# A change to a kernel

A Trainium2 kernel in raw Bass. Each change is traced through the code before it is run; then its result is given, and at the end why.

## The inputs

The reference program's inputs, by name, type and shape:

~~~text
x: float32 [2, 512, 256]
ctx_768: float32 [2, 1024, 192]
L0_attn_w1: float32 [256, 256]
L0_attn_b1: float32 [256]
L0_attn_ww: float32 [496, 256]
L0_attn_bw: float32 [496]
L0_attn_w2: float32 [256, 256]
L0_attn_b2: float32 [256]
L0_attn_gamma: float32 [256]
L0_attn_beta: float32 [256]
L0_xattn_g_x: float32 [256]
L0_xattn_b_x: float32 [256]
L0_xattn_g_c: float32 [192]
L0_xattn_b_c: float32 [192]
L0_xattn_Wq: float32 [256, 1024]
L0_xattn_Wk: float32 [192, 1024]
L0_xattn_Wv: float32 [192, 1024]
L0_xattn_Wo: float32 [1024, 256]
L0_ffn_bn_gamma: float32 [256]
L0_ffn_bn_beta: float32 [256]
L0_ffn_w_q: float32 [2048, 256]
L0_ffn_keys_p: float32 [8, 64, 2, 128]
L0_ffn_down: float32 [16384, 256]
L0_ffn_up: float32 [16384, 256]
L1_attn_w_ln_z: float32 [256, 256]
L1_attn_b_ln_z: float32 [256]
L1_attn_w_dt: float32 [256, 256]
L1_attn_b_dt: float32 [256]
L1_attn_w_y: float32 [256, 256]
L1_attn_b_y: float32 [256]
L1_attn_w_yact: float32 [256, 256]
L1_attn_b_yact: float32 [256]
L1_attn_h0: float32 [256]
L1_attn_w_fc: float32 [1024, 256]
L1_attn_b_fc: float32 [1024]
L1_attn_w_fcact: float32 [1024, 256]
L1_attn_b_fcact: float32 [1024]
L1_attn_w_out: float32 [256, 1024]
L1_attn_b_out: float32 [256]
L1_attn_g_sio: float32 [256]
L1_attn_g_ffn: float32 [256]
L1_xattn_q_w: float32 [256, 256]
L1_xattn_q_b: float32 [256]
L1_xattn_kv_w: float32 [192, 512]
L1_xattn_kv_b: float32 [512]
L1_xattn_proj_w: float32 [256, 256]
L1_xattn_proj_b: float32 [256]
L1_ffn_n1_w: float32 [256]
L1_ffn_n2_w: float32 [256]
L1_ffn_wq: float32 [256, 256]
L1_ffn_wk: float32 [256, 256]
L1_ffn_wv: float32 [256, 256]
L1_ffn_wo: float32 [256, 256]
L1_ffn_qn_w: float32 [16]
L1_ffn_kn_w: float32 [16]
L1_ffn_gate_w: float32 [4, 256]
L1_ffn_e0_up: float32 [512, 256]
L1_ffn_e0_down: float32 [256, 512]
L1_ffn_e1_w1: float32 [512, 256]
L1_ffn_e1_w2: float32 [512, 256]
L1_ffn_e1_down: float32 [256, 512]
L1_ffn_e2_l1: float32 [512, 256]
L1_ffn_e2_l2: float32 [512, 512]
L1_ffn_e2_l3: float32 [512, 512]
L1_ffn_e2_l4: float32 [256, 512]
L1_ffn_e3_down: float32 [256, 256]
L1_ffn_e3_up: float32 [512, 256]
L1_ffn_e3_out: float32 [256, 512]
~~~

## The kernel

This version passes the check below. Parts that the changes do not touch are left out, as marked.

~~~python
from contextlib import ExitStack
import concourse.bass as bass
import numpy as np
from concourse import mybir
from concourse.alu_op_type import AluOpType as ALU
ACT = mybir.ActivationFunctionType
AX = mybir.AxisListType
F32 = mybir.dt.float32
U32 = mybir.dt.uint32
P = 128
BATCH, SEQ, DIM = 2, 512, 256
TOKENS = BATCH * SEQ
TILES = TOKENS // P
SEQ_TILES = SEQ // P
DC = DIM // P
# ... lines 16 to 18 left out
BANK = 512
HEADS = 16
TAPS = 31
PK_HEADS, PK_DIM, PK_KEYS, TOP = 8, 128, 64, 8
EXPERTS = PK_KEYS * PK_KEYS
PICKS = PK_HEADS * TOP
FF, HID, GATES = 1024, 512, 4
# ... lines 26 to 29 left out
    def sb(self, name, shape, dtype=F32):
        return self.ctx.enter_context(self.nc.sbuf_tensor(f"{self.stage}_{name}", shape, dtype))
    def sem(self, name):
        return self.nc.alloc_semaphore(f"{self.stage}_{name}")
class Psum:
    def __init__(self, tensor):
        self.all = tensor
        self.banks = [tensor[:, n * BANK:(n + 1) * BANK] for n in range(8)]
        self.norm_sems = {}
def hold(dve, semaphore, value, scratch):
    dve.wait_ge(semaphore, value)
    dve.memset(scratch, 0.0)
class Counted:
    def __init__(self, semaphore):
        self.semaphore, self.base = semaphore, 0
    def wait(self, engine, value):
        engine.wait_ge(self.semaphore, self.base + value)
    def used(self, increments):
        self.base += increments
class Chain:
    def __init__(self, engine, semaphore, turn=0, per_turn=0):
        self.engine, self.semaphore, self.count = engine, semaphore, 0
        self.turn, self.per_turn = turn, per_turn
    def link(self, instruction, scratch=None):
        self.count += 1
        instruction.then_inc(self.semaphore, 1)
        value = self.turn * self.per_turn + self.count
        if scratch is not None:
            hold(self.engine, self.semaphore, value, scratch)
        else:
            self.engine.wait_ge(self.semaphore, value)
    def end(self):
        assert self.count == self.per_turn, (self.count, self.per_turn)
def load_row(eng, dst, row, semaphore):
    eng.dma_start(dst, row.partition_broadcast(P)).then_inc(semaphore, 16)
# ... lines 65 to 68 left out
def constants(nc, names):
    ident = names.sb("ident", [P, P])
    made = names.sem("ident_steps")
    with nc.Block() as block:
        @block.gpsimd
        def _(pool):
            chain = Chain(pool, made)
            chain.link(pool.memset(ident[:], 0.0))
            chain.link(pool.affine_select(out=ident[:], in_=ident[:], compare_op=ALU.not_equal, fill=1.0,
                                          base=0, pattern=[[-1, P]], channel_multiplier=1))
    return ident
NORM_SEMS = ("steps", "variance_ready", "root_ready", "rows_ready", "turned", "bank_read")
def norm(nc, stage, psum, ident, src, width, eps, centre=True, out_tok=None, out_feat=None,
         kw=P, gain=None, shift=None, loads=None, loaded=None, src_in=None):
    bank = psum.banks
# ... lines 84 to 86 left out
    with ExitStack() as ctx:
# ... lines 88 to 95 left out
        dve_steps, variance_ready, root_ready, rows_ready, turned, bank_read = (
            psum.norm_sems[n] for n in NORM_SEMS)
        groups = [(g, c) for g in range(tiles // per_bank) for c in range(chunks)]
        with nc.Block() as block:
# ... lines 100 to 104 left out
            def _(dve):
                chain = Chain(dve, dve_steps.semaphore, dve_steps.base, 1)
# ... lines 107 to 114 left out
                if centre:
                    dve.tensor_scalar(spread[:], moments[:, :, 1], eps, None, ALU.add).then_inc(variance_ready.semaphore, 1)
                else:
                    chain.link(dve.tensor_tensor(power[:], moments[:, :, 0], moments[:, :, 0], ALU.mult))
                    dve.scalar_tensor_tensor(out=spread[:], in0=moments[:, :, 1], scalar=eps, in1=power[:],
                                             op0=ALU.add, op1=ALU.add).then_inc(variance_ready.semaphore, 1)
                root_ready.wait(dve, 1)
                chain.link(dve.reciprocal(rstd[:], root[:]))
                for t in range(tiles):
                    if centre:
                        dve.tensor_scalar(normed[:, t, :], src[:, t, :], moments[:, t, 0:1], rstd[:, t:t + 1],
                                          ALU.subtract, ALU.mult).then_inc(rows_ready.semaphore, 1)
                    else:
                        dve.tensor_scalar(normed[:, t, :], src[:, t, :], rstd[:, t:t + 1], None,
                                          ALU.mult).then_inc(rows_ready.semaphore, 1)
# ... lines 130 to 148 left out
            if out_feat is not None:
                @block.tensor
                def _(pe):
                    for n, (g, c) in enumerate(groups):
                        if n >= 2:
                            bank_read.wait(pe, n - 1)
                        for k in range(per_bank):
                            t = g * per_bank + k
                            rows_ready.wait(pe, t + 1)
# ... lines 158 to 167 left out
def dynamic_conv(nc, dram, psum, ident, x):
    bank = psum.banks
    with ExitStack() as ctx:
        names = Names(nc, ctx, "conv")
        y = names.sb("y", [P, TILES, DIM])
        yt = names.sb("yt", [P, DC, TOKENS])
# ... lines 174 to 213 left out
        with nc.Block() as block:
            @block.tensor
            def _(pe):
                pe.wait_ge(weights_in, 16 * 8)
                for t in range(TILES):
                    pair = t // 2
                    if t % 2 == 0 and pair >= 2:
                        pe.wait_ge(h_ready, pair - 1)
# ... lines 222 to 253 left out
                for t in range(TILES):
                    pair = t // 2
                    pe.wait_ge(convt_ready, 2 * (t // 4) + 2)
                    if t % 2 == 0 and pair >= 2:
                        pe.wait_ge(mixed_ready, pair - 1)
# ... lines 259 to 264 left out
            def _(act):
                for n in range(DC * 2):
                    g, c = n // DC, n % DC
                    act.wait_ge(h_turned, n + 1)
                    act.activation(ht[:, c, g * BANK:(g + 1) * BANK], bank[2 + n % 2][:], ACT.Copy).then_inc(ht_ready, 1)
# ... lines 270 to 278 left out
            def _(dve):
                chain = Chain(dve, dve_steps)
                dve.wait_ge(weights_in, 16 * 8)
                for pair in range(TILES // 2):
                    dve.wait_ge(h_made, pair + 1)
                    dve.tensor_tensor(h[:, 2 * pair:2 * pair + 2, :], by_tile(bank[pair % 2]), over_tiles(b1, 2),
                                      ALU.add).then_inc(h_ready, 1)
# ... lines 286 to 309 left out
                def weight(t, k):
                    return taps[:, t, k, :].unsqueeze(2).to_broadcast([P, HEADS, DIM // HEADS])
                for t in range(TILES):
# ... lines 313 to 315 left out
                    else:
                        j = t - SEQ_TILES
                        chain.link(dve.tensor_tensor(by_head(older[:, j, :]), by_head(h[:, j, :]), weight(t, 0), ALU.mult))
                        dve.tensor_tensor(conv[:, t, :], conv[:, t, :], older[:, j, :], ALU.add).then_inc(conv_ready, 1)
                for pair in range(TILES // 2):
                    both = slice(2 * pair, 2 * pair + 2)
                    dve.wait_ge(out_made, pair + 1)
                    chain.link(dve.tensor_tensor(mixed[:, both, :], by_tile(bank[pair % 2]), over_tiles(b2, 2), ALU.add))
                    dve.tensor_tensor(mixed[:, both, :], mixed[:, both, :], y[:, both, :], ALU.add).then_inc(mixed_ready, 1)
        norm(nc, "conv_out", psum, ident, mixed, DIM, 1e-5, out_tok=conv)
        with nc.Block() as block:
            @block.vector
            def _(dve):
                steps = Chain(dve, names.sem("residual_steps"))
# ... lines 330 to 332 left out
class Attention:
    def __init__(self, nc, names, psum, ident, acc, heads, groups, keys, causal=False, add_from=0):
        self.bank, self.ident, self.acc = psum.banks, ident, acc
# ... lines 336 to 372 left out
        self.added = names.sem("added")
        self.dve_steps = names.sem("dve_steps")
        self.wo_in = names.sem("wo_in")
        self.primer = names.sb("primer", [P, 1])
# ... lines 377 to 390 left out
    def tensor(self, pe, turn, fill):
# ... lines 392 to 403 left out
        for s in range(n_steps + 5):
# ... lines 405 to 434 left out
            if s >= 5 and (s - 5) % SEQ_TILES == 0 and (s - 5) // SEQ_TILES < n_units:
                unit = (s - 5) // SEQ_TILES
                b, head = divmod(unit, self.heads)
                done = (unit + 1) * SEQ_TILES
                pe.wait_ge(self.taken_a, turn * n_steps + done)
                if not self.causal:
                    pe.wait_ge(self.taken_b, turn * n_steps + done)
                if head == 0:
                    if b > 0:
                        pe.wait_ge(self.added, turn * 2 * BATCH + 2 * b)
# ... lines 445 to 447 left out
                for k in range(self.key_tiles):
                    q0 = k * P if self.causal else 0
                    last = pe.matmul(self.bank[6][rows, q0:SEQ], self.v[:, b * self.key_tiles + k, rows],
                                     self.turned[:, unit % 2, k, q0:SEQ], start=k == 0, stop=k == self.key_tiles - 1,
                                     skip_group_check=True)
# ... lines 453 to 470 left out
    def take_chunk(self, eng, copy, j, done):
# ... lines 472 to 481 left out
        last.then_inc(done, 1)
# ... lines 483 to 516 left out
    def vector(self, dve, turn, copy):
        n_steps = self.steps
        chain = Chain(dve, self.dve_steps, turn, BATCH + (n_steps if self.causal else 0))
# ... lines 520 to 522 left out
        for s in range(n_steps + 5):
# ... lines 524 to 549 left out
            if s >= 6 and (s - 6) % period == ends:
# ... lines 551 to 553 left out
                dve.tensor_tensor(self.out_t[:], self.bank[6][:], self.scale_t[:], ALU.mult).then_inc(self.out_ready, 1)
# ... lines 555 to 558 left out
    def add_products(self, dve, turn, b):
        lo = self.add_from
        for half in range(2):
            tiles = slice(b * SEQ_TILES + 2 * half, b * SEQ_TILES + 2 * half + 2)
            dve.wait_ge(self.projected, turn * 2 * BATCH + 2 * b + half + 1)
            dve.tensor_tensor(self.acc[:, tiles, lo:], self.acc[:, tiles, lo:],
                              by_tile(self.bank[7 - half])[:, :, lo:], ALU.add).then_inc(self.added, 1)
def cross_attention(nc, dram, psum, ident, x):
    head_dim, heads = 64, 2
    groups = HEADS // heads
    with ExitStack() as ctx:
# ... lines 570 to 592 left out
        core = Attention(nc, names, psum, ident, x, heads, groups, KEYS)
        core.finish_chunks(("v", n) for n in range(BATCH * KEYS // BANK))
        n_chunks = len(core.chunks)
        def fill(pe, turn, kind, n, dst):
            if (kind, n) == ("q", 0):
                pe.wait_ge(qkv_in, turn * 48 + 48)
            if kind == "q":
                for c in range(DC):
                    last = pe.matmul(dst[:], wq[:, c, :], zt[:, c, n * BANK:(n + 1) * BANK], start=c == 0, stop=c == DC - 1)
            elif kind == "k":
                for c in range(2):
                    last = pe.matmul(dst[:], wk[:, c, :], ct[:, c, n * BANK:(n + 1) * BANK], start=c == 0, stop=c == 1)
# ... lines 605 to 611 left out
        with nc.Block() as block:
            @block.gpsimd
            def _(pool):
                for head in range(heads):
                    pool.memset(core.qm[:, head, :], 0.0).then_inc(core.zeroed, 1)
                pool.memset(core.primer[:], 0.0).then_inc(core.exped, 1)
            @block.sync
            def _(sync):
# ... lines 620 to 627 left out
                with sync.Fori(1, groups) as turn:
# ... lines 629 to 633 left out
            def _(pe):
                with pe.Fori(0, groups) as turn:
                    core.tensor(pe, turn, fill)
            @block.scalar
            def _(act):
# ... lines 639 to 641 left out
                with act.Fori(0, groups) as turn:
                    core.scalar(act, turn, copy)
            @block.vector
            def _(dve):
                def copy(dst, src, kind, rows):
                    if kind == "q":
                        return dve.tensor_scalar(dst, src, head_dim ** -0.5, None, ALU.mult)
                    return dve.tensor_copy(dst, src)
                dve.wait_ge(core.zeroed, heads)
                with dve.Fori(0, groups) as turn:
                    core.vector(dve, turn, copy)
def product_key_experts(nc, dram, psum, ident, x):
    bank = psum.banks
    sides = 2 * PK_HEADS
    slots = EXPERTS // P
    cols = 16
    blocks = P // 2 // cols
    with ExitStack() as ctx:
        names = Names(nc, ctx, "picks")
        yt = names.sb("yt", [P, DC, TOKENS])
        down = names.sb("down", [P, DC, EXPERTS])
        up = names.sb("up", [P, slots, DIM])
        chosen = names.sb("chosen", [P, TILES + 1, 3, P // 2])
        gates = names.sb("gates", [P, slots, SEQ])
        made, gelued = names.sem("made"), names.sem("gelued")
        iota_side = names.sb("iota_side", [P, PK_KEYS])
        wq_in, keys_in, bn_in = names.sem("wq_in"), names.sem("keys_in"), names.sem("bn_in")
        down_in, up_in = names.sem("down_in"), names.sem("up_in")
        with ExitStack() as early:
            inner = Names(nc, early, "picks_early")
            xnt = inner.sb("xnt", [P, DC, TOKENS])
            fused = inner.sb("fused", [P, DC, sides * PK_KEYS])
            with ExitStack() as earliest:
                first = Names(nc, earliest, "picks_first")
                wq = first.sb("wq", [P, sides, DIM])
                keys = first.sb("keys", [P, sides, PK_KEYS])
                gamma, beta = first.sb("gamma", [P, DC]), first.sb("beta", [P, DC])
                def loads(sync):
                    sync.dma_start(wq[:], dram["L0_ffn_w_q"]).then_inc(wq_in, 16)
                    sync.dma_start(keys[:], dram["L0_ffn_keys_p"]).then_inc(keys_in, 16)
                    sync.dma_start(gamma[:], dram["L0_ffn_bn_gamma"]).then_inc(bn_in, 16)
                    sync.dma_start(beta[:], dram["L0_ffn_bn_beta"]).then_inc(bn_in, 16)
                    sync.dma_start(down[:], dram["L0_ffn_down"]).then_inc(down_in, 16)
                    sync.dma_start(up[:], dram["L0_ffn_up"]).then_inc(up_in, 16)
                norm(nc, "picks_norm", psum, ident, x, DIM, 1e-5, out_feat=yt, loads=loads)
                batch_norm_and_keys(nc, first, bank, yt, xnt, fused, wq, keys, gamma, beta,
# ... lines 688 to 783 stand in the diff
                        dve.tensor_tensor(rows, rows, bank[tile][:, 0:DIM], ALU.add).then_inc(added, 1)
def batch_norm_and_keys(nc, names, bank, yt, xnt, fused, wq, keys, gamma, beta, wq_in, keys_in, bn_in, iota_side):
    sides = 2 * PK_HEADS
    stats = names.sb("bn_stats", [P, DC, TOKENS // BANK, 6])
    moments = names.sb("bn_moments", [P, DC, 2])
    spread = names.sb("bn_spread", [P, DC])
    root = names.sb("bn_root", [P, DC])
    gain = names.sb("bn_gain", [P, DC])
    shift = names.sb("bn_shift", [P, DC])
    dve_steps = names.sem("bn_steps")
    spread_ready, root_ready = names.sem("bn_spread_ready"), names.sem("bn_root_ready")
    fused_made = names.sem("fused_made")
    with nc.Block() as block:
        @block.gpsimd
        def _(pool):
            pool.iota(iota_side[:], pattern=[[1, PK_KEYS]], base=0, channel_multiplier=0,
                      allow_small_or_imprecise_dtypes=True)
        @block.tensor
        def _(pe):
            pe.wait_ge(wq_in, 16)
            pe.wait_ge(keys_in, 16)
            for c in range(DC):
                for side in range(sides):
                    n, k = divmod(c * sides + side, 8)
                    last = pe.matmul(bank[n][:, k * PK_KEYS:(k + 1) * PK_KEYS], wq[:, side, c * P:(c + 1) * P],
                                     keys[:, side, :], start=True, stop=True)
# ... lines 810 to 812 left out
        def _(act):
            act.wait_ge(spread_ready, 1)
            act.activation(root[:], spread[:], ACT.Sqrt).then_inc(root_ready, 1)
            for n in range(DC * sides // 8):
                c, part = divmod(n, sides // 8)
                act.wait_ge(fused_made, n + 1)
                act.activation(fused[:, c, part * BANK:(part + 1) * BANK], bank[n], ACT.Copy)
        @block.vector
        def _(dve):
            chain = Chain(dve, dve_steps)
            for c in range(DC):
                for n in range(TOKENS // BANK):
                    last = dve.bn_stats(stats[:, c, n, :], yt[:, c, n * BANK:(n + 1) * BANK])
# ... lines 826 to 829 left out
            dve.tensor_scalar(spread[:], moments[:, :, 1], 1e-5, None, ALU.add).then_inc(spread_ready, 1)
# ... lines 831 to 833 left out
            chain.link(dve.tensor_tensor(gain[:], gain[:], gamma[:], ALU.mult))
            chain.link(dve.tensor_tensor(shift[:], moments[:, :, 0], gain[:], ALU.mult))
            chain.link(dve.tensor_tensor(shift[:], beta[:], shift[:], ALU.subtract))
            for c in range(DC):
                dve.tensor_scalar(xnt[:, c, :], yt[:, c, :], gain[:, c:c + 1], shift[:, c:c + 1], ALU.mult, ALU.add)
def pick(nc, names, psum, ident, xnt, fused, chosen, iota_side, yt, down, gates, down_in, made, gelued):
    bank = psum.banks
    pairs = [psum.all[:, 2 * n * BANK:2 * (n + 1) * BANK] for n in range(2)]
    sides, H = 2 * PK_HEADS, PK_HEADS
    scores = names.sb("scores", [P, 2, sides, PK_KEYS])
# ... lines 844 to 857 left out
    turns = TILES // 2
    some = EXPERTS // P // TILES
    with nc.Block() as block:
        @block.scalar
        def _(act):
# ... lines 863 to 871 left out
            for tile in range(TILES):
                u = tile % 2
                for m in range(tile * some, tile * some + some):
                    act.wait_ge(made, m + 1)
                    act.activation(gates[:, m, :], bank[6 + m % 2], ACT.Gelu).then_inc(gelued, 1)
# ... lines 877 to 879 left out
                for half in range(2):
                    r = slice(64 * half, 64 * half + 64)
                    last = act.activation(
                        chosen[r, tile, :, :],
# ... lines 884 to 887 left out
            act.activation(chosen[:, 0:TILES, 2, :], chosen[:, 0:TILES, 2, :], ACT.Sigmoid)
        @block.tensor
        def _(pe):
            def score(tile):
# ... lines 892 to 894 left out
                for part in range(2):
                    for c in range(DC):
                        last = pe.matmul(bank[2 * u + part], xnt[:, c, tile * P:(tile + 1) * P],
                                         fused[:, c, part * BANK:(part + 1) * BANK], start=c == 0, stop=c == DC - 1)
# ... lines 899 to 902 left out
            for tile in range(TILES):
                u = tile % 2
                for m in range(tile * some, tile * some + some):
                    if m >= 2:
                        pe.wait_ge(gelued, m - 1)
                    for c in range(DC):
                        last = pe.matmul(bank[6 + m % 2], down[:, c, m * P:(m + 1) * P], yt[:, c, 0:BANK],
                                         start=c == 0, stop=c == DC - 1)
                    last.then_inc(made, 1)
# ... lines 912 to 969 left out
def gated_scan(nc, dram, psum, ident, x):
    bank = psum.banks
    with ExitStack() as ctx:
# ... lines 973 to 982 left out
        with ExitStack() as early:
# ... lines 984 to 995 left out
            made, acted, negated = inner.sem("made"), inner.sem("acted"), inner.sem("negated")
            scanned, y_made, gated_ready = inner.sem("scanned"), inner.sem("y_made"), inner.sem("gated_ready")
            turned, added, dve_steps = inner.sem("turned"), inner.sem("added"), inner.sem("dve_steps")
# ... lines 999 to 1013 left out
            with nc.Block() as block:
                @block.tensor
                def _(pe):
                    pe.wait_ge(square_in, 16 * 9)
                    n = 0
                    for k in ("ln_z", "dt", "yact"):
                        for m, b in spots:
# ... lines 1021 to 1025 left out
                            last.then_inc(made, 1)
# ... lines 1027 to 1041 left out
                def _(act):
                    act.wait_ge(negated, 1)
                    n = 0
                    for m, b in spots:
                        act.wait_ge(made, n + 1)
# ... lines 1047 to 1049 left out
                    for m, b in spots:
                        act.wait_ge(made, n + 1)
# ... lines 1052 to 1056 left out
                    for m, b in spots:
                        act.wait_ge(made, n + 1)
# ... lines 1059 to 1062 left out
                def _(dve):
                    chain = Chain(dve, dve_steps)
                    dve.wait_ge(square_in, 16 * 9)
                    dve.tensor_scalar(minus_dt[:], bias["dt"][:], -1.0, None, ALU.mult).then_inc(negated, 1)
                    for n, (m, b) in enumerate(spots):
# ... lines 1068 to 1070 left out
                        dve.tensor_tensor_scan(h[:, m, part], keep[:, m, part], open_z[:, m, part], h0[:, m:m + 1],
                                               ALU.mult, ALU.add).then_inc(scanned, 1)
                    for n, (m, b) in enumerate(spots):
# ... lines 1074 to 1076 left out
                        dve.scalar_tensor_tensor(out=gated[:, m, part], in0=bank[4 + n], scalar=bias["y"][:, m:m + 1],
                                                 in1=act_y[:, m, part], op0=ALU.add, op1=ALU.mult).then_inc(gated_ready, 1)
                    for pair in range(TILES // 2):
                        both = slice(2 * pair, 2 * pair + 2)
                        dve.wait_ge(turned, pair + 1)
                        dve.tensor_tensor(y[:, both, :], y[:, both, :], by_tile(bank[pair]), ALU.add).then_inc(added, 1)
# ... lines 1083 to 1087 left out
        made, multiplied, out_made, stored = (names.sem(n) for n in ("ff_made", "ff_multiplied", "ff_out_made", "ff_stored"))
        steps = names.sem("ff_steps")
        jobs = [(b, f) for b in range(BATCH) for f in range(FF // P)]
        with nc.Block() as block:
            @block.tensor
            def _(pe):
                pe.wait_ge(ff_in, 16 * 5)
                for n, (b, f) in enumerate(jobs):
# ... lines 1096 to 1107 left out
                    last.then_inc(made, 1)
# ... lines 1109 to 1125 left out
            def _(dve):
# ... lines 1127 to 1130 left out
                for n, (b, f) in enumerate(jobs):
                    dve.wait_ge(acted, n + 1)
                    dve.wait_ge(made, n + 1)
                    dve.scalar_tensor_tensor(out=hidden[:, f, b * BANK:(b + 1) * BANK], in0=bank[2 + n % 2],
                                             scalar=b_ff[:, 0, f:f + 1], in1=act_h[:, n % 2, :], op0=ALU.add,
                                             op1=ALU.mult).then_inc(multiplied, 1)
                for pair in range(TILES // 2):
                    both = slice(2 * pair, 2 * pair + 2)
                    dve.wait_ge(out_made, pair + 1)
                    dve.tensor_tensor(x[:, both, :], x[:, both, :], by_tile(bank[4 + pair]), ALU.add).then_inc(stored, 1)
QUAD = 4
HEAD = DIM // HEADS
def quad_attention(nc, names, psum, ident, acc, q, k, v, wo_dram, keys, causal=False, add_from=0):
# ... lines 1144 to 1146 left out
    core = Attention(nc, names, psum, ident, acc, QUAD, groups, keys, causal=causal, add_from=add_from)
# ... lines 1148 to 1153 left out
    core.v_ready = v_packed
# ... lines 1155 to 1161 left out
    with nc.Block() as block:
        @block.gpsimd
        def _(pool):
            chain = Chain(pool, pool_steps)
            if causal:
# ... lines 1167 to 1169 left out
                chain.link(pool.affine_select(out=mask[:], in_=mask[:], compare_op=ALU.is_ge, fill=-3e38, base=0,
                                              pattern=[[-1, P]], channel_multiplier=1))
# ... lines 1172 to 1175 left out
            pool.memset(core.primer[:], 0.0).then_inc(core.exped, 1)
            def pack(dst, src, turn, tiles, done):
# ... lines 1178 to 1183 left out
                last.then_inc(done, 1)
# ... lines 1185 to 1221 left out
def small_cross_attention(nc, dram, psum, ident, x):
    bank = psum.banks
    with ExitStack() as ctx:
# ... lines 1225 to 1227 left out
        with ExitStack() as early:
            inner = Names(nc, early, "small_early")
            yt = inner.sb("yt", [P, DC, TOKENS])
# ... lines 1231 to 1242 left out
            with nc.Block() as block:
# ... lines 1244 to 1260 left out
                def _(dve):
                    dve.wait_ge(loaded, 16 * 6)
                    for t in range(CTX_TILES):
                        dve.wait_ge(kv_made, t + 1)
                        dve.tensor_tensor(kv[:, t, :], bank[t % 4], bkv[:], ALU.add).then_inc(kv_ready, 1)
                    for pair in range(TILES // 2):
                        dve.wait_ge(q_made, pair + 1)
                        dve.tensor_tensor(q[:, 2 * pair:2 * pair + 2, :], by_tile(bank[4 + pair]), over_tiles(bq, 2),
                                          ALU.add).then_inc(q_ready, 1)
# ... lines 1270 to 1284 left out
def normed_heads(nc, dram, psum, ident, x, y, qkv, gains, gains_in):
    bank = psum.banks
    with ExitStack() as ctx:
# ... lines 1288 to 1296 left out
        made, taken, power_ready, root_ready, steps = (
            names.sem(n) for n in ("made", "taken", "power_ready", "root_ready", "steps"))
# ... lines 1299 to 1305 left out
        with nc.Block() as block:
            @block.tensor
            def _(pe):
                pe.wait_ge(loaded, 32)
                for t in range(TILES):
# ... lines 1311 to 1317 left out
                    last.then_inc(made, 1)
            @block.scalar
            def _(act):
                for t in range(TILES):
                    act.wait_ge(made, t + 1)
# ... lines 1323 to 1327 left out
            def _(dve):
# ... lines 1329 to 1334 left out
                dve.tensor_scalar(power[:], power[:], 1.0 / HEAD, 1.1920929e-07, ALU.mult, ALU.add).then_inc(power_ready, 1)
# ... lines 1336 to 1348 left out
def mixture(nc, dram, psum, ident, x, y, gains, gains_in):
    bank = psum.banks
    with ExitStack() as ctx:
# ... lines 1352 to 1398 left out
        weights = names.sb("weights", [P, TILES, GATES])
        numbers = names.sb("numbers", [P, GATES])
        gate_made, shifted, exped, steps = (names.sem(n) for n in ("gate_made", "shifted", "exped", "steps"))
        numbered, made = names.sem("numbered"), names.sem("made")
        taken = {"act": names.sem("taken_act"), "dve": names.sem("taken_dve")}
        with nc.Block() as block:
            @block.gpsimd
            def _(pool):
                pool.iota(numbers[:], pattern=[[1, GATES]], base=0, channel_multiplier=0,
                          allow_small_or_imprecise_dtypes=True).then_inc(numbered, 1)
            @block.tensor
            def _(pe):
# ... lines 1411 to 1417 left out
                for n, (name, src, dst, kind, part, m) in enumerate(jobs):
# ... lines 1419 to 1424 left out
                    if kind == "out":
                        for k in range(2):
                            t = part * SEQ_TILES + 2 * m + k
# ... lines 1428 to 1430 left out
                    else:
                        for c in range(chunks):
                            last = pe.matmul(bank[n % 4], w[name][:, c, m * P:(m + 1) * P],
                                             src[:, c, part * BANK:(part + 1) * BANK], start=c == 0, stop=c == chunks - 1)
                    last.then_inc(made, 1)
            @block.scalar
            def _(act):
                act.wait_ge(shifted, 1)
                act.activation(logits[:], logits[:], ACT.Exp).then_inc(exped, 1)
                for n, (name, src, dst, kind, part, m) in enumerate(jobs):
                    if engine_of[n] != "act":
                        continue
                    act.wait_ge(made, n + 1)
                    used = reader(dst, part, n)
                    if used is not None and m == 0:
                        act.wait_ge(made, max(used, n) + 1)
                    act.activation(dst[:, m, part * BANK:(part + 1) * BANK], bank[n % 4],
                                   ACT.Silu if kind == "silu" else ACT.Gelu).then_inc(taken["act"], 1)
            @block.vector
            def _(dve):
                chain = Chain(dve, steps)
# ... lines 1452 to 1456 left out
                dve.tensor_tensor(logits[:], logits[:], top[:].unsqueeze(2).to_broadcast([P, TILES, GATES]),
# ... lines 1458 to 1460 left out
                chain.link(dve.tensor_reduce(total[:], logits[:], AX.X, ALU.add))
                chain.link(dve.reciprocal(total[:], total[:]))
                chain.link(dve.tensor_tensor(probs[:, :, 0:GATES], logits[:],
                                             total[:].unsqueeze(2).to_broadcast([P, TILES, GATES]), ALU.mult))
# ... lines 1465 to 1471 left out
                chain.link(dve.tensor_tensor(total[:], best[:, :, 0], best[:, :, 1], ALU.add))
                chain.link(dve.tensor_scalar(total[:], total[:], 1e-8, None, ALU.add))
                chain.link(dve.reciprocal(total[:], total[:]))
                chain.link(dve.tensor_tensor(share[:], best[:, :, 0:2], total[:].unsqueeze(2).to_broadcast([P, TILES, 2]),
                                             ALU.mult))
                dve.wait_ge(numbered, 1)
                for k in range(2):
                    both = [P, TILES, GATES]
                    chain.link(dve.tensor_tensor(hit[:, k], which_f[:, :, k:k + 1].to_broadcast(both),
                                                 numbers[:].unsqueeze(1).to_broadcast(both), ALU.is_equal))
                    chain.link(dve.tensor_tensor(hit[:, k], hit[:, k], share[:, :, k:k + 1].to_broadcast(both), ALU.mult))
                chain.link(dve.tensor_tensor(weights[:], hit[:, 0], hit[:, 1], ALU.add))
                for n, (name, src, dst, kind, part, m) in enumerate(jobs):
                    if engine_of[n] != "dve":
                        continue
                    dve.wait_ge(made, n + 1)
                    if kind == "times":
                        source = writer(dst, part, n - m)
                        dve.wait_ge(taken["act"], place[source])
                        half = dst[:, m, part * BANK:(part + 1) * BANK]
                        last = dve.tensor_tensor(half, half, bank[n % 4], ALU.mult)
                    else:
                        for k in range(2):
                            t = part * SEQ_TILES + 2 * m + k
                            last = dve.scalar_tensor_tensor(
                                out=y[:, t, MASKED:], in0=bank[n % 4][:, k * DIM + MASKED:(k + 1) * DIM],
                                scalar=weights[:, t, dst:dst + 1], in1=y[:, t, MASKED:], op0=ALU.mult, op1=ALU.add)
                    last.then_inc(taken["dve"], 1)
                dve.wait_ge(taken["dve"], place[-1])
                dve.tensor_tensor(x[:], x[:], y[:], ALU.add)
STAGES = [dynamic_conv, cross_attention, product_key_experts, gated_scan, small_cross_attention, last_block]
START, STOP = 0, 99
def build(nc, dram, out):
    with ExitStack() as ctx:
        names = Names(nc, ctx, "all")
        psum = Psum(ctx.enter_context(nc.psum_tensor("psum", [P, 8 * BANK], F32)))
# ... lines 1508 to 1519 left out
        ident = constants(nc, names)
# ... lines 1521 to 1533 left out
def _chunked(w, kw=P):
    k, n = w.shape
    return np.ascontiguousarray(w.reshape(k // kw, kw, n).transpose(1, 0, 2))
def _by_feature(v, kw=P):
    return np.ascontiguousarray(v.reshape(-1, kw).T)
def _quads(w):
    out = np.zeros((HEADS // QUAD, QUAD, P // QUAD, w.shape[1]), w.dtype)
    out[:, :, :HEAD] = w.reshape(HEADS // QUAD, QUAD, HEAD, w.shape[1])
    return out.reshape(HEADS // QUAD, P, w.shape[1])
def layouts(a):
    out = {"x": a["x"].reshape(TOKENS, DIM)}
    for name in ("w1", "ww", "w2"):
        out[f"L0_attn_{name}"] = _turned(a[f"L0_attn_{name}"])
    for name in ("b1", "bw", "b2", "gamma", "beta"):
        out[f"L0_attn_{name}"] = a[f"L0_attn_{name}"]
    out["ctx"] = a["ctx_768"].reshape(BATCH * KEYS, CTX)
    for name, kw in (("g_x", P), ("b_x", P), ("g_c", CK), ("b_c", CK)):
        out[f"L0_xattn_{name}"] = _by_feature(a[f"L0_xattn_{name}"], kw)
    for name, kw in (("Wq", P), ("Wk", CK), ("Wv", CK)):
        w = a[f"L0_xattn_{name}"]
        out[f"L0_xattn_{name}"] = w.reshape(w.shape[0] // kw, kw, w.shape[1] // P, P).transpose(2, 1, 0, 3)
    out["L0_xattn_Wo"] = a["L0_xattn_Wo"].reshape(-1, P, DIM)
    out["L0_ffn_w_q"] = a["L0_ffn_w_q"].reshape(2 * PK_HEADS, PK_DIM, DIM).transpose(1, 0, 2)
    out["L0_ffn_keys_p"] = a["L0_ffn_keys_p"].transpose(3, 2, 0, 1).reshape(PK_DIM, 2 * PK_HEADS, PK_KEYS)
# ... lines 1558 to 1564 stand in the diff
        out[f"L1_attn_w_{name}"] = _turned(a[f"L1_attn_w_{name}"])
        out[f"L1_attn_b_{name}"] = _by_feature(a[f"L1_attn_b_{name}"])
    for name in ("w_fc", "w_fcact", "w_out"):
        out[f"L1_attn_{name}"] = _turned(a[f"L1_attn_{name}"])
    out["L1_attn_h0"] = _by_feature(a["L1_attn_h0"])
    out["L1_attn_b_out"] = a["L1_attn_b_out"]
    out["L1_attn_gains"] = np.stack([_by_feature(a["L1_attn_g_sio"]), _by_feature(a["L1_attn_g_ffn"])], 1)
    out["L1_attn_b_ff"] = np.stack([_by_feature(a["L1_attn_b_fc"]), _by_feature(a["L1_attn_b_fcact"])], 1)
    out["ctx_t"] = _turned(out["ctx"], CK)
    out["L1_xattn_kv_w"] = _chunked(a["L1_xattn_kv_w"], CK)
    out["L1_xattn_q_w"] = _chunked(a["L1_xattn_q_w"])
    for name in ("kv_b", "q_b", "proj_b"):
        out[f"L1_xattn_{name}"] = a[f"L1_xattn_{name}"]
    out["L1_xattn_proj_w"] = _quads(a["L1_xattn_proj_w"])
    out["L1_ffn_gains"] = np.stack([_by_feature(a["L1_ffn_n1_w"]), _by_feature(a["L1_ffn_n2_w"])], 1)
    out["L1_ffn_wqkv"] = np.concatenate([_turned(a[f"L1_ffn_{name}"]) for name in ("wq", "wk", "wv")], axis=2)
    out["L1_ffn_head_gain"] = np.concatenate([a["L1_ffn_qn_w"], a["L1_ffn_kn_w"]])
    out["L1_ffn_wo"] = _quads(np.ascontiguousarray(a["L1_ffn_wo"].T))
    for name in ("gate_w", "e0_up", "e0_down", "e1_w1", "e1_w2", "e1_down", "e2_l1", "e2_l2", "e2_l3", "e2_l4",
                 "e3_down", "e3_up", "e3_out"):
        out[f"L1_ffn_{name}"] = _turned(a[f"L1_ffn_{name}"])
    return out
def kernel(**inputs):
# ... lines 1588 to 1591 left out
    for name, a in layouts({k: np.asarray(v) for k, v in inputs.items()}).items():
        a = np.ascontiguousarray(a)
        arrays[f"in_{name}"] = a
        dram[name] = nc.dram_tensor(f"in_{name}", a.shape, mybir.dt.from_np(a.dtype), kind="ExternalInput").ap()
# ... lines 1596 to 1598 left out
    return result.results[0]["out_0"].reshape(BATCH, SEQ, DIM)
~~~

## The check

Each version is built for the chip and then run in the instruction-level simulator with its race detector on. The run must end, and the outputs must be finite and agree with the reference within bounds. A version can fail by a data race, a semaphore race, a deadlock, NaN or inf, wrong values, a read of memory that it has not written, or a refusal by the build. The simulator fills memory that was never written with NaN and refuses most reads of bytes that still belong to an earlier tile.

## Change 1, to the kernel above

~~~diff
--- before.py
+++ after.py
@@ -688,96 +688,111 @@
                                     wq_in, keys_in, bn_in, iota_side)
             pick(nc, inner, psum, ident, xnt, fused, chosen, iota_side, yt, down, gates, down_in, made, gelued)
         deep = 4
-        rows_hot = names.sb("rows_hot", [P, deep, cols, PK_KEYS])
-        cols_hot = names.sb("cols_hot", [P, deep, cols, PK_KEYS])
+        row_numbers = names.sb("row_numbers", [P, P])
+        col_numbers = names.sb("col_numbers", [P, 2 * slots])
+        high = names.sb("high", [P, TILES, P // 2])
+        rows_hot = names.sb("rows_hot", [P, deep, cols, P])
+        cols_hot = names.sb("cols_hot", [P, deep, cols, 2 * slots])
+        numbered, placed = names.sem("numbered"), names.sem("placed")
         rows_compared, cols_ready = names.sem("rows_compared"), names.sem("cols_ready")
         rows_ready = names.sem("rows_ready")
         weights_made, weighed = names.sem("weights_made"), names.sem("weighed")
-        summed, added, spare_ready = names.sem("summed"), names.sem("added"), names.sem("spare_ready")
+        summed, added = names.sem("summed"), names.sem("added")
         n_blocks = SEQ_TILES * blocks
-        turns = n_blocks // deep
         assert blocks == deep
         with nc.Block() as block:
             @block.tensor
             def _(pe):
+                def weights(tile):
+                    for u in range(blocks):
+                        block_no = tile * blocks + u
+                        pe.wait_ge(cols_ready, block_no + 1)
+                        pe.wait_ge(rows_ready, block_no + 1)
+                        pe.wait_ge(weighed, block_no + 1)
+                        for k in range(cols):
+                            at = (k % 8) * 2 * slots
+                            last = pe.matmul(bank[4 + 2 * (u % 2) + k // 8][:, at:at + 2 * slots],
+                                             rows_hot[:, u, k, :], cols_hot[:, u, k, :], start=True, stop=True)
+                        last.then_inc(weights_made, 1)
+                def times_up(tile):
+                    pe.wait_ge(weighed, (tile + 1) * blocks + 2)
+                    if tile >= SEQ_TILES:
+                        pe.wait_ge(added, tile - SEQ_TILES + 1)
+                    for m in range(slots):
+                        at = (tile % SEQ_TILES) * P
+                        last = pe.matmul(bank[tile % SEQ_TILES][:, 0:DIM], gates[:, m, at:at + P], up[:, m, :],
+                                         start=m == 0, stop=m == slots - 1)
+                    last.then_inc(summed, 1)
                 pe.wait_ge(up_in, 16)
-                def weigh_and_sum(b):
-                    with pe.Fori(0, turns) as turn:
-                        for u in range(deep):
-                            block_no = b * n_blocks + turn * deep + u
-                            pe.wait_ge(cols_ready, block_no + 1)
-                            pe.wait_ge(weighed, block_no + 1)
-                            pe.wait_ge(rows_ready, block_no + 1)
-                            pe.matmul(bank[4 + 2 * (u % 2)][:, 0:1], ident[:], ident[:, 0:1], start=True, stop=True)
-                            for k in range(cols):
-                                for side in range(2):
-                                    r = slice(64 * side, 64 * side + 64)
-                                    for parity in range(2):
-                                        o = slice(64 * parity, 64 * parity + 64)
-                                        last = pe.matmul(bank[4 + 2 * (u % 2) + side][o, k * slots:(k + 1) * slots],
-                                                         rows_hot[r, u, k, :], cols_hot[r, u, k, parity::2],
-                                                         start=k == 0, stop=k == cols - 1, skip_group_check=True)
-                            last.then_inc(weights_made, 1)
-                    pe.wait_ge(weighed, b * n_blocks + n_blocks + 2)
-                    pe.wait_ge(added, b * SEQ_TILES + 1)
-                    for tile in range(SEQ_TILES):
+                for tile in range(TILES):
+                    weights(tile)
+                    if tile % SEQ_TILES:
+                        times_up(tile - 1)
+                    if tile % SEQ_TILES == SEQ_TILES - 1:
+                        times_up(tile)
+                    if tile == SEQ_TILES - 1:
                         for m in range(slots):
-                            last = pe.matmul(bank[tile][:, 0:DIM], gates[:, m, tile * P:(tile + 1) * P], up[:, m, :],
-                                             start=m == 0, stop=m == slots - 1)
-                        last.then_inc(summed, 1)
-                weigh_and_sum(0)
-                for m in range(slots):
-                    if m >= 4:
-                        pe.wait_ge(gelued, slots + m - 3)
-                    for c in range(DC):
-                        last = pe.matmul(bank[4 + m % 4], down[:, c, m * P:(m + 1) * P],
-                                         yt[:, c, BANK:2 * BANK], start=c == 0, stop=c == DC - 1)
-                    last.then_inc(made, 1)
-                pe.wait_ge(gelued, 2 * slots)
-                weigh_and_sum(1)
+                            if m >= 4:
+                                pe.wait_ge(gelued, slots + m - 3)
+                            for c in range(DC):
+                                last = pe.matmul(bank[4 + m % 4], down[:, c, m * P:(m + 1) * P],
+                                                 yt[:, c, BANK:2 * BANK], start=c == 0, stop=c == DC - 1)
+                            last.then_inc(made, 1)
+                        pe.wait_ge(gelued, 2 * slots)
             @block.scalar
             def _(act):
                 act.wait_ge(summed, SEQ_TILES)
                 for m in range(slots):
                     act.wait_ge(made, slots + m + 1)
                     act.activation(gates[:, m, :], bank[4 + m % 4], ACT.Gelu).then_inc(gelued, 1)
-            numbers = iota_side[:].unsqueeze(1).to_broadcast([P, cols, PK_KEYS])
             @block.gpsimd
             def _(pool):
+                pool.iota(row_numbers[:], pattern=[[1, P]], base=0, channel_multiplier=0,
+                          allow_small_or_imprecise_dtypes=True).then_inc(numbered, 1)
+                for side in range(2):
+                    pool.wait_ge(numbered, side + 1)
+                    pool.iota(col_numbers[side * P // 2:(side + 1) * P // 2, :], pattern=[[1, 2 * slots]],
+                              base=-side * slots, channel_multiplier=0,
+                              allow_small_or_imprecise_dtypes=True).then_inc(numbered, 1)
                 with pool.Fori(0, TILES) as tile:
                     for u in range(deep):
-                        block_no = tile * deep + u
-                        pool.wait_ge(rows_compared, block_no + 1)
-                        weight = chosen[:, tile, 2, u * cols:(u + 1) * cols].unsqueeze(2).to_broadcast([P, cols, PK_KEYS])
+                        pool.wait_ge(rows_compared, tile * deep + u + 1)
+                        weight = chosen[:, tile, 2, u * cols:(u + 1) * cols].unsqueeze(2).to_broadcast([P, cols, P])
                         pool.tensor_tensor(rows_hot[:, u], rows_hot[:, u], weight, ALU.mult).then_inc(rows_ready, 1)
             @block.vector
             def _(dve):
-                primer = names.sb("primer", [P, 4])
+                primer = names.sb("primer", [P, 3])
                 for n in range(2):
                     dve.memset(primer[:, n:n + 1], 0.0).then_inc(weighed, 1)
-                dve.memset(primer[:, 2:3], 0.0).then_inc(added, 1)
-                dve.memset(chosen[:, TILES], 0.0).then_inc(spare_ready, 1)
-                dve.wait_ge(spare_ready, 1)
+                chain = Chain(dve, placed)
+                dve.memset(chosen[:, TILES], 0.0)
+                first, second = chosen[:, 0:TILES, 0, :], chosen[:, 0:TILES, 1, :]
+                chain.link(dve.tensor_scalar(high[:], second, float(slots), float(PK_KEYS), ALU.is_ge, ALU.mult))
+                dve.tensor_tensor(first, first, high[:], ALU.add)
+                chain.link(dve.scalar_tensor_tensor(out=second, in0=high[:], scalar=-slots / PK_KEYS, in1=second,
+                                                    op0=ALU.mult, op1=ALU.add))
+                dve.wait_ge(numbered, 3)
                 def hot(tile, u):
-                    for buffer, row, done in ((rows_hot, 0, rows_compared), (cols_hot, 1, cols_ready)):
-                        picks = chosen[:, tile, row, u * cols:(u + 1) * cols].unsqueeze(2).to_broadcast(
-                            [P, cols, PK_KEYS])
-                        dve.tensor_tensor(buffer[:, u], picks, numbers, ALU.is_equal).then_inc(done, 1)
+                    for buffer, row, numbers, done in ((rows_hot, 0, row_numbers, rows_compared),
+                                                       (cols_hot, 1, col_numbers, cols_ready)):
+                        shape = [P, cols, numbers.shape[1]]
+                        picks = chosen[:, tile, row, u * cols:(u + 1) * cols].unsqueeze(2).to_broadcast(shape)
+                        dve.tensor_tensor(buffer[:, u], picks, numbers[:].unsqueeze(1).to_broadcast(shape),
+                                          ALU.is_equal).then_inc(done, 1)
                 hot(0, 0)
                 hot(0, 1)
                 with dve.Fori(0, BATCH) as b:
-                    hold(dve, gelued, b * slots + slots, primer[:, 3:4])
-                    with dve.Fori(0, turns) as turn:
+                    hold(dve, gelued, b * slots + slots, primer[:, 2:3])
+                    with dve.Fori(0, SEQ_TILES) as turn:
+                        tile = b * SEQ_TILES + turn
                         for u in range(deep):
-                            tile = b * SEQ_TILES + turn
                             hot(tile + (u + 2) // deep, (u + 2) % deep)
-                            dve.wait_ge(weights_made, b * n_blocks + turn * deep + u + 1)
-                            for side in range(2):
-                                tokens = gates[:, :, bass.ds(turn * P + u * cols + side * P // 2, cols)].rearrange(
-                                    "p m k -> p k m")
-                                last = dve.tensor_tensor(tokens, tokens, bank[4 + 2 * (u % 2) + side].rearrange(
-                                    "p (k m) -> p k m", m=slots), ALU.mult)
-                            last.then_inc(weighed, 1)
+                            dve.wait_ge(weights_made, tile * blocks + u + 1)
+                            tokens = gates[:, :, bass.ds(turn * P, P)].rearrange(
+                                "p m (s k) -> p k s m", s=2)[:, u * cols:(u + 1) * cols]
+                            pair = psum.all[:, (4 + 2 * (u % 2)) * BANK:(6 + 2 * (u % 2)) * BANK]
+                            dve.tensor_tensor(tokens, tokens, pair.rearrange("p (k s m) -> p k s m", s=2, m=slots),
+                                              ALU.mult).then_inc(weighed, 1)
                     for tile in range(SEQ_TILES):
                         dve.wait_ge(summed, b * SEQ_TILES + tile + 1)
                         rows = x[:, bass.ds(b * SEQ_TILES + tile, 1), :].rearrange("p t d -> p (t d)")
@@ -1558,7 +1573,7 @@
     for name in ("bn_gamma", "bn_beta"):
         out[f"L0_ffn_{name}"] = _by_feature(a[f"L0_ffn_{name}"])
     for name in ("down", "up"):
-        w = a[f"L0_ffn_{name}"][:EXPERTS].reshape(PK_KEYS, PK_KEYS // 2, 2, DIM).transpose(1, 2, 0, 3)
+        w = a[f"L0_ffn_{name}"][:EXPERTS].reshape(PK_KEYS, 2, PK_KEYS // 2, DIM).transpose(2, 1, 0, 3)
         w = w.reshape(EXPERTS, DIM)
         out[f"L0_ffn_{name}"] = _turned(w) if name == "down" else _chunked(w)
     for name in ("ln_z", "dt", "y", "yact"):
~~~

### Trace

1. Hunks in order.
   - Buffers: `rows_hot` widens to `[P, 4, 16, 128]`. `cols_hot` stays 64 wide. `row_numbers`, `col_numbers` and `high` are new.
   - Semaphores: `numbered` and `placed` are new, and `spare_ready` goes.
   - Tensor: `weights(tile)` on banks 4 to 7 and `times_up(tile)` on banks 0 to 3, unrolled over 8 tiles, with the 32 Gelu matmuls after tile 3.
   - Pool: three iotas, and a wider multiply.
   - Vector: a rewrite of `chosen` rows 0 and 1, two compares per block, and one multiply over a bank pair. The `added` primer goes.
   - Host: a new expert order for `down` and `up`.

2. Do the new indices name the right expert? Here `slots = 32`. `high` is 64 where the column is at least 32, else 0. `first` becomes row + 64·hi, and `second` becomes column + 64·(−0.5) = column − 32 when hi. The host reshapes to (row, hi, low) and transposes to (low, hi, row), so an expert sits at slot `low`, partition `hi*64 + row`. These agree: row 5, column 40 becomes partition 69, slot 8 on both sides.

3. Does one 128-deep matmul keep the two token halves apart? On partitions 0 to 63 `col_numbers` is 0..63, and on 64 to 127, with `base=-side * slots`, it is −32..31. A low column of 8 hits index 8 on the first half and index 40 on the second. Output columns 0..31 thus hold only the first token's picks and 32..63 only the second's; the other half contributes zeros. The layout is `(k s m)`, 16·2·32 = 1024 floats, exactly banks 4,5 or 6,7. All 1024 are written (`at` runs 0 to 448 in each bank, 64 wide), so no PSUM word is read unwritten. Every matmul is `start=True, stop=True`; the bank-wide bit clear that the Trainium skill's PSUM page describes harms nothing, since nothing accumulates.

4. Does the gates view match? `gates[:, :, ds(turn*P, P)]` as `p m (s k) -> p k s m` sliced at `u*16` gives `[P,16,2,32]`, token `turn*128 + s*64 + k`. The old code used `turn * P + u * cols + side * P // 2`, which is the same token. There are three free dims and one PSUM input, and the PSUM side is contiguous across two banks; VectorE reading several banks in one instruction is stated for trn2.

5. Bank reuse on 4 to 7. Two primers set `weighed` to 2. Block 0 needs 1, block 2 needs 3 (block 0 done) and block 31 needs 32 (30 blocks done, so block 29 too). Block n shares its pair with n−2, so its reader has finished.

6. Hot-slot reuse. At block n Vector writes slot `(u + 2) % deep`, last used by block n−2. It has already waited for `weights_made` = n, that is blocks 0..n−1. Pool's in-place multiply of that slot preceded its matmul by `rows_ready`, so that is ordered too. Vector issues 34 compares for each buffer, while Pool and PE consume 32. The last two read `chosen[:, 8]`, set to zero by the memset.

7. Is that memset ordered now that `spare_ready` is gone? The first link's wait is on the `tensor_scalar` behind it. The PSUM page calls the VectorE queue strict FIFO, and the unlinked `dve.tensor_tensor(first, first, high[:], ALU.add)` likewise stands before the second link. Neither touches bytes that its neighbour writes. `high` is read only after link 1's wait, and both rewritten rows only after link 2's. The in-place `second` is same-position. Pool reads row 2 of `chosen` only, after `rows_compared`.

8. Number tables: Pool increments `numbered` to 1, 2, 3 with waits at 1 and 2, and Vector waits for 3 before the first compare. Both halves of `col_numbers` are written by then.

9. `times_up`. For tile 0 it waits for `weighed` ≥ 6, that is 2 + 4 blocks; for tile 7, 34 = 2 + 32. Gates of the tile are therefore multiplied before PE reads them. Tile 4 writes bank 0 again after `added` ≥ 1, the first add of batch 0; tile 7 waits for 4. With the primer gone these counts are exact. Batch 0 has no reader to wait for in this block.

10. Could the order lock? PE runs weights 0, weights 1, times 0, weights 2, times 1, weights 3, times 2, times 3, then Gelu. Times 0 needs blocks 0..3, whose matmuls are already issued. Vector reaches them without needing `summed`. After block 15 Vector waits for `summed` 1..4, which PE supplies. ACT waits for `summed` 4, then `made` 33 to 64. PE waits for `gelued` 64 before weights 4. Vector's second `hold` waits for the same 64. Weights 4 needs `cols_ready` 17, supplied in turn 3 by `hot(4, 0)`. No cycle appears.

11. Gelu for batch 1: PE overwrites banks 4 to 7 after times 3 waited for `weighed` 18, so every Vector read is done. ACT overwrites `gates` after all four sums. Vector's multiplies reach ACT through `weighed` and `summed`.

12. Space per partition in this phase: `yt` 8192, `down` 32768, `up` 32768, `chosen` 6912, `gates` 65536, `iota_side` 256, `rows_hot` 32768, `cols_hot` 16384, `row_numbers` 512, `col_numbers` 256, `high` 2048, `primer` 12. That is 198412 bytes. `ident` adds 512, and `x`, read as `[P, 8, 256]`, 8192: 207116. The skill's SBUF page gives about 208 KiB, leaving about 5,700. The early scope is closed by then. Allocations in lines 1508 to 1519 are left out, so the total stays open by that much. Semaphores rise by one net; their total cannot be formed.

13. Remaining operands: iota starts at partitions 0 and 64, Pool touches SBUF only, and the compare inputs all start at partition 0. None breaks a stated rule.

14. Nothing found fails. The riskiest new access is the pair-wide PSUM read beside PE's next block on the same pair, closed by `pe.wait_ge(weighed, block_no + 1)`. The residual risk is the narrow SBUF margin. The forecast is a pass.

Verdict before the run: it passes the check (chance of passing: 80 in 100).

### Result

The version passed the check.

## Why change 1 passed

A near version failed with a data race:

~~~text
RaceCondition: Serialization hazard (Pool instruction with Q7 core 4 writing SBUF partitions 64-79 then Pool instruction with Q7 core 0 writing SBUF partitions 64-79): the earlier instruction is Pool instruction #13 and engine Pool is only synchronized with Pool instructions through #12 when the current instruction issues; two Q7 cores both reading, or both writing, the same 16 SBUF partitions at the same time can corrupt data and hang the Pool engine (seen on trn2 hardware). Make the Pool engine wait for the earlier instruction's completion before it issues the current one.
Earlier instruction:
[cut]
~~~

From that version to this one:

~~~diff
--- before.py
+++ after.py
@@ -751,4 +751,5 @@
                           allow_small_or_imprecise_dtypes=True).then_inc(numbered, 1)
                 for side in range(2):
+                    pool.wait_ge(numbered, side + 1)
                     pool.iota(col_numbers[side * P // 2:(side + 1) * P // 2, :], pattern=[[1, 2 * slots]],
                               base=-side * slots, channel_multiplier=0,
~~~

The easiest place to break was the run of three iotas on Pool. The `row_numbers` iota starts at partition 0, so core 4 writes partitions 64-79. The `col_numbers` iota for side 1 starts at partition 64, and since cores are counted from the operand's start partition, core 0 writes 64-79. These are different buffers, so looking for shared bytes finds nothing.

The rule comes from the message: two Q7 cores must not both write the same 16 partitions at once, and Pool must wait for the earlier instruction first. The near version lacks only `pool.wait_ge(numbered, side + 1)`. Its message names core 4, then core 0, on partitions 64-79, with Pool synchronized only through #12. Pool instruction #13 is likely the `row_numbers` iota, and the later one the side-1 iota.

With the line, side 0 waits for 1, which completes `row_numbers`, and side 1 waits for 2. The two `col_numbers` iotas use partitions 0-63 and 64-127, so they share no group. Pool's later multiply spans all partitions again, but it waits on `rows_compared`, which Vector raises only after `dve.wait_ge(numbered, 3)`.

On a chip. No chip run of this version is shown, and a pass in the simulator leaves that open.

The trace in hindsight. The forecast was right, but the trace's reasons miss the real risk. Step 8 counted the waits ("waits at 1 and 2") yet used them only to show that Vector finds both halves written; it did not ask which cores write which partitions. Step 13 noted the starts at 0 and 64 and stopped at "None breaks a stated rule". Step 14 named the bank-pair read as riskiest.

Step 1 is false: "the 32 Gelu matmuls" are 32 groups of `DC` = 2, so 64 matmuls.

The byte total of 207116 recounts. Step 12 left the space open over unprinted allocations; the pass shows that the build found room. The pass also settles the open semaphore total and, in the simulator, the unlinked Vector memset of step 7.

To carry over. When consecutive Pool instructions start at different partitions, map each one's cores from its own start partition, and check that a completion wait separates any two that put different cores on the same 16 partitions, even in different buffers.
